# A change to a kernel

A Trainium2 kernel in Tile for eight cores. Each change is traced through the code before it is run; then its result is given, and at the end why.

## The inputs

From the reference program:

~~~python
kernel_name = 'mk_cond_resid_d1_seqx_r4_d36b50'
def setup_float32(seed: int=0):
    np.random.seed(seed)
    _w = jnp.asarray
    def _rec_inputs():
        import jax
        import jax.numpy as jnp
        _rk = jax.random.key(0)
        x = -0.0005207 + 1.001 * jax.random.normal(jax.random.fold_in(_rk, 1), (8, 512, 256), jnp.float32)
        _lenS = 512 - jax.random.randint(jax.random.fold_in(_rk, 7), (8,), 0, max(1, 512 // 4) + 1, jnp.int32)
        _lenS2 = 512 - jax.random.randint(jax.random.fold_in(_rk, 8), (8,), 0, max(1, 512 // 4) + 1, jnp.int32)
        fside_Bx8_0 = jax.random.uniform(jax.random.fold_in(_rk, 11), (8, 8), jnp.float32, 0.0, 0.556406)
        condB_sharedgateprob = jax.random.uniform(jax.random.fold_in(_rk, 12), (8,), jnp.float32, 0.0, 0.794948)
        return (x, fside_Bx8_0, condB_sharedgateprob)
    x, fside_Bx8_0, condB_sharedgateprob = _rec_inputs()
    def _L0_cond_setup():
        import jax, jax.numpy as jnp
        import numpy as np
        E, B, S, D, F = (8, 2, 256, 256, 1024)
        key = jax.random.key(0)
        ks = jax.random.split(key, 9)
        sc_d = 1.0 / np.sqrt(D)
        sc_f = 1.0 / np.sqrt(F)
        hidden_states = jax.random.normal(ks[0], (B, S, D), dtype=jnp.float32)
        gating_probs = jax.nn.softmax(jax.random.normal(ks[1], (B, E), dtype=jnp.float32), axis=-1)
        shared_gate_prob = jax.nn.sigmoid(jax.random.normal(ks[2], (B, 1), dtype=jnp.float32))
        Wg = jax.random.normal(ks[3], (E, D, F), dtype=jnp.float32) * sc_d
        Wu = jax.random.normal(ks[4], (E, D, F), dtype=jnp.float32) * sc_d
        Wd = jax.random.normal(ks[5], (E, F, D), dtype=jnp.float32) * sc_f
        Sg = jax.random.normal(ks[6], (D, F), dtype=jnp.float32) * sc_d
        Su = jax.random.normal(ks[7], (D, F), dtype=jnp.float32) * sc_d
        Sd = jax.random.normal(ks[8], (F, D), dtype=jnp.float32) * sc_f
        return {'hidden_states': hidden_states, 'gating_probs': gating_probs, 'shared_gate_prob': shared_gate_prob, 'Wg': Wg, 'Wu': Wu, 'Wd': Wd, 'Sg': Sg, 'Su': Su, 'Sd': Sd}
    _L0_cond_all = _L0_cond_setup()
    _L0_cond_in = {k: v for k, v in _L0_cond_all.items() if k in ('Wg', 'Wu', 'Wd', 'Sg', 'Su', 'Sd')}
    del _L0_cond_all
    return {'x': x, 'fside_Bx8_0': fside_Bx8_0, 'condB_sharedgateprob': condB_sharedgateprob, 'L0_cond_Wg': _L0_cond_in['Wg'], 'L0_cond_Wu': _L0_cond_in['Wu'], 'L0_cond_Wd': _L0_cond_in['Wd'], 'L0_cond_Sg': _L0_cond_in['Sg'], 'L0_cond_Su': _L0_cond_in['Su'], 'L0_cond_Sd': _L0_cond_in['Sd']}
def setup_inputs():
    return {k: jnp.asarray(v).astype(jnp.bfloat16) for k, v in setup_float32(0).items()}
~~~

## The kernel

This version passes the check below.

~~~python
from concourse import bass, mybir
from concourse.libnrt import PhysicalAddress, get_dma_mask_from_physical, logical_to_physical_core_id
from concourse.masks import make_identity
BF = mybir.dt.bfloat16
F32 = mybir.dt.float32
ACT = mybir.ActivationFunctionType
ALU = mybir.AluOpType
PE = mybir.EngineType.PE
POOL = mybir.EngineType.Pool
SP = mybir.EngineType.SP
AX = ("core_a", "core_b", "hbm")
NE = 9
NDEFER = 3
N_WARM = 8
def input_shard_spec():
    return {
        "x": (AX, None, None),
        "fside_Bx8_0": (AX, None),
        "condB_sharedgateprob": (AX,),
    }
def kernel(tc, ins, outs):
    nc = tc.nc
    x = ins["x"]
    Wg, Wu, Wd = ins["L0_cond_Wg"], ins["L0_cond_Wu"], ins["L0_cond_Wd"]
    Sg, Su, Sd = ins["L0_cond_Sg"], ins["L0_cond_Su"], ins["L0_cond_Sd"]
    out = outs[0]
    with (
        tc.sbuf_pool(name="const", bufs=1) as cpool,
        tc.sbuf_pool(name="wts", bufs=1) as wpool,
        tc.sbuf_pool(name="work", bufs=4) as work,
        tc.sbuf_pool(name="hp", bufs=8 * NDEFER + 5) as hp,
        tc.psum_pool(name="ps_o", bufs=1) as ps_o,
        tc.psum_pool(name="ps_gu", bufs=3) as ps_gu,
    ):
        warm = cpool.tile([128, 256], BF, name="warm")
        nc.vector.memset(warm[:], 0.5)
        x_sb = cpool.tile([128, 4, 256], BF, name="x_sb")
        for hf in range(2):
            nc.sync.dma_start(out=x_sb[:, 2 * hf:2 * hf + 2, :],
                              in_=x[0, hf * 256:(hf + 1) * 256, :].rearrange("(c p) d -> p c d", p=128))
        ident = cpool.tile([128, 128], BF, name="ident")
        make_identity(nc, ident[:])
        tbl = cpool.tile([128, 1], BF, name="tbl")
        nc.scalar.activation(tbl[:], warm[:, 0:1], ACT.Silu)
        gb = cpool.tile([128, 9], BF, name="gb")
        wg, wu, wd = [], [], []
        for e in range(NE):
            g_src = (Wg[e] if e < 8 else Sg[:, :]).rearrange("(k p) f -> p k f", p=128)
            u_src = (Wu[e] if e < 8 else Su[:, :]).rearrange("(k p) f -> p k f", p=128)
            d_src = (Wd[e] if e < 8 else Sd[:, :]).rearrange("(c p) d -> p c d", p=128)
            cuts = [(0, 2), (2, 4), (4, 8)] if e == 0 else [(0, 8)]
            gm, um, dm = {}, {}, {}
            for lo, hi in cuts:
                tg = wpool.tile([128, 2, (hi - lo) * 128], BF, name=f"wg{e}_{lo}")
                tu = wpool.tile([128, 2, (hi - lo) * 128], BF, name=f"wu{e}_{lo}")
                td = wpool.tile([128, hi - lo, 256], BF, name=f"wd{e}_{lo}")
                nc.sync.dma_start(out=tg[:], in_=g_src[:, :, lo * 128:hi * 128])
                nc.sync.dma_start(out=tu[:], in_=u_src[:, :, lo * 128:hi * 128])
                if e == 0 and lo == 0:
                    nc.sync.dma_start(out=gb[:, 0:8], in_=ins["fside_Bx8_0"][:, :].to_broadcast([128, 8]))
                    nc.sync.dma_start(out=gb[:, 8:9], in_=ins["condB_sharedgateprob"][:].unsqueeze(1).to_broadcast([128, 1]))
                nc.sync.dma_start(out=td[:], in_=d_src[:, lo:hi, :])
                for c in range(lo, hi):
                    gm[c] = (tg, (c - lo) * 128)
                    um[c] = (tu, (c - lo) * 128)
                    dm[c] = (td, c - lo)
            wg.append(gm)
            wu.append(um)
            wd.append(dm)
        coef = cpool.tile([128, 9], F32, name="coef")
        om = cpool.tile([128, 1], F32, name="om")
        nc.gpsimd.tensor_copy(out=coef[:, 8:9], in_=gb[:, 8:9])
        nc.gpsimd.tensor_scalar(out=om[:], in0=gb[:, 8:9], scalar1=-1.0, scalar2=1.0, op0=ALU.mult, op1=ALU.add)
        nc.gpsimd.tensor_scalar(out=coef[:, 0:8], in0=gb[:, 0:8], scalar1=om[:, 0:1], scalar2=None, op0=ALU.mult)
        mine = [cpool.tile([128, 256], BF, name=f"mine{s}") for s in range(4)]
        every = [cpool.tile([128, 8, 256], BF, name=f"every{s}") for s in range(4)]
        xT = [cpool.tile([128, 512], BF, name=f"xT{k}") for k in range(2)]
        po = [ps_o.tile([128, 2, 256], F32, name=f"po{i}") for i in range(2)]
        def down(e, c, h, s, first, last):
            nc.tensor.matmul(po[s % 2][:, s // 2, :], lhsT=h[:, s * 128:(s + 1) * 128], rhs=wd[e][c][0][:, wd[e][c][1], :],
                             start=first and s < 2, stop=last, skip_group_check=True)
        with (
            tc.manual_schedule(engines={PE}),
            tc.collective(replica_groups=[list(range(8))], shared_outs=[t[:] for t in every], sems=4) as cc,
        ):
            pw = ps_gu.tile([128, 256], F32, name="pw", tag="u")
            for i in range(N_WARM):
                nc.tensor.matmul(pw[:], lhsT=warm[:, 0:128], rhs=warm[:], start=True, stop=True)
            for hf in range(2):
                for k in range(2):
                    pt = ps_gu.tile([128, 256], BF, name="pt", tag="g" if k == 0 else "u")
                    for c in range(2):
                        nc.tensor.transpose(pt[:, c * 128:(c + 1) * 128], x_sb[:, 2 * hf + c, k * 128:(k + 1) * 128], ident[:])
                    (nc.vector.tensor_copy if k == 0 else nc.scalar.copy)(out=xT[k][:, hf * 256:(hf + 1) * 256], in_=pt[:])
            def gate_up(p, w, c, halves):
                t, o = w[c]
                for i in range(halves):
                    n = 512 // halves
                    for k in range(2):
                        nc.tensor.matmul(p[:, i * n:(i + 1) * n], lhsT=t[:, k, o:o + 128], rhs=xT[k][:, i * n:(i + 1) * n],
                                         start=k == 0 and i == 0, stop=k == 1 and i == halves - 1, skip_group_check=halves > 1)
            pend = []
            hs = []
            n = 0
            for e in range(NE):
                for c in range(8):
                    pg = ps_gu.tile([128, 512], F32, name="pg", tag="g")
                    pu = ps_gu.tile([128, 512], F32, name="pu", tag="u")
                    gate_up(pg, wg[e], c, 2 if e == 0 and c == 0 else 1)
                    gate_up(pu, wu[e], c, 1)
                    sg = work.tile([128, 512], BF, name="sg")
                    nc.scalar.activation(sg[:], pg[:], ACT.Silu)
                    h = hp.tile([128, 512], BF, name="h")
                    nc.vector.scalar_tensor_tensor(out=h[:], in0=pu[:], scalar=coef[:, e:e + 1], in1=sg[:], op0=ALU.mult, op1=ALU.mult)
                    if e >= NE - NDEFER:
                        hs.append((e, c, h))
                    else:
                        pend.append((e, c, h))
                    if len(pend) > 2 or (e >= NE - NDEFER and pend):
                        pe_, pc_, ph_ = pend.pop(0)
                        for s in range(4):
                            down(pe_, pc_, ph_, s, first=n == 0, last=False)
                        n += 1
            for s in range(4):
                for i, (e, c, h) in enumerate(hs):
                    down(e, c, h, s, first=False, last=i == len(hs) - 1)
                nc.vector.tensor_tensor(out=mine[s][:], in0=po[s % 2][:, s // 2, :], in1=x_sb[:, s, :], op=ALU.add)
            for arm in tc.SwitchCoreId([POOL, SP]):
                rank = arm.logical % 8
                base = arm.logical - rank
                phys = [logical_to_physical_core_id(base + r, arm.node_id_4) for r in range(8)]
                dst = PhysicalAddress.from_phys(phys[0], node_id=arm.node_id_4)
                masks = [get_dma_mask_from_physical(phys[r], phys[0]) for r in range(8)]
                if rank == 0:
                    cc.wait_entry_barrier(synchronizes=[every[0][:]])
                    total = sum(bin(m).count("1") for m in masks[1:])
                    for s in range(4):
                        nc.sync.dma_start(out=out[0, s * 128:(s + 1) * 128, :], in_=mine[s][:])
                        cc.wait_inc(cc.sems[s], total, acquire=[every[s][:]])
                        nc.sync.dma_start(out=out[1:8, s * 128:(s + 1) * 128, :].rearrange("b p d -> p b d"), in_=every[s][:, 1:8, :])
                else:
                    for s in range(4):
                        cc.remote_dma(every[s][:, rank, :], mine[s][:], remote_sem=cc.sems[s],
                                      pid=dst.pnc, routing_id=dst.rid, dma_engine_mask=masks[rank])
~~~

## The check

Each version is built for the chip and then run in the instruction-level simulator with its race detector on. The run must end, and the outputs must be finite and agree with the reference within bounds. A version can fail by a data race, a semaphore race, a deadlock, NaN or inf, wrong values, a read of memory that it has not written, or a refusal by the build. The simulator fills memory that was never written with NaN and refuses most reads of bytes that still belong to an earlier tile. Tile gives a tile its slot at its first write; tiles of one tag take their slots in the order in which the code first writes them, while other ready work may be reordered; a deadlock over slots is found when the kernel is built.

## Change 1, to the kernel above

~~~diff
--- before.py
+++ after.py
@@ -10,7 +10,10 @@
 SP = mybir.EngineType.SP
 AX = ("core_a", "core_b", "hbm")
 NE = 9
-NDEFER = 3
+PLAIN0 = 2
+PLAIN1 = 12
+RESERVE = 2
+LAG = 5
 N_WARM = 8
 def input_shard_spec():
     return {
@@ -28,9 +31,11 @@
         tc.sbuf_pool(name="const", bufs=1) as cpool,
         tc.sbuf_pool(name="wts", bufs=1) as wpool,
         tc.sbuf_pool(name="work", bufs=4) as work,
-        tc.sbuf_pool(name="hp", bufs=8 * NDEFER + 5) as hp,
+        tc.sbuf_pool(name="tp", bufs=3) as tp,
+        tc.sbuf_pool(name="hp", bufs=13) as hp,
+        tc.sbuf_pool(name="sp", bufs=9) as sp,
         tc.psum_pool(name="ps_o", bufs=1) as ps_o,
-        tc.psum_pool(name="ps_gu", bufs=3) as ps_gu,
+        tc.psum_pool(name="ps_gu", bufs=2) as ps_gu,
     ):
         warm = cpool.tile([128, 256], BF, name="warm")
         nc.vector.memset(warm[:], 0.5)
@@ -49,24 +54,23 @@
             u_src = (Wu[e] if e < 8 else Su[:, :]).rearrange("(k p) f -> p k f", p=128)
             d_src = (Wd[e] if e < 8 else Sd[:, :]).rearrange("(c p) d -> p c d", p=128)
             cuts = [(0, 2), (2, 4), (4, 8)] if e == 0 else [(0, 8)]
-            gm, um, dm = {}, {}, {}
+            gm, um = {}, {}
             for lo, hi in cuts:
                 tg = wpool.tile([128, 2, (hi - lo) * 128], BF, name=f"wg{e}_{lo}")
                 tu = wpool.tile([128, 2, (hi - lo) * 128], BF, name=f"wu{e}_{lo}")
-                td = wpool.tile([128, hi - lo, 256], BF, name=f"wd{e}_{lo}")
                 nc.sync.dma_start(out=tg[:], in_=g_src[:, :, lo * 128:hi * 128])
                 nc.sync.dma_start(out=tu[:], in_=u_src[:, :, lo * 128:hi * 128])
                 if e == 0 and lo == 0:
                     nc.sync.dma_start(out=gb[:, 0:8], in_=ins["fside_Bx8_0"][:, :].to_broadcast([128, 8]))
                     nc.sync.dma_start(out=gb[:, 8:9], in_=ins["condB_sharedgateprob"][:].unsqueeze(1).to_broadcast([128, 1]))
-                nc.sync.dma_start(out=td[:], in_=d_src[:, lo:hi, :])
                 for c in range(lo, hi):
                     gm[c] = (tg, (c - lo) * 128)
                     um[c] = (tu, (c - lo) * 128)
-                    dm[c] = (td, c - lo)
+            td = wpool.tile([128, 8, 256], BF, name=f"wd{e}")
+            nc.sync.dma_start(out=td[:], in_=d_src)
             wg.append(gm)
             wu.append(um)
-            wd.append(dm)
+            wd.append(td)
         coef = cpool.tile([128, 9], F32, name="coef")
         om = cpool.tile([128, 1], F32, name="om")
         nc.gpsimd.tensor_copy(out=coef[:, 8:9], in_=gb[:, 8:9])
@@ -75,10 +79,40 @@
         mine = [cpool.tile([128, 256], BF, name=f"mine{s}") for s in range(4)]
         every = [cpool.tile([128, 8, 256], BF, name=f"every{s}") for s in range(4)]
         xT = [cpool.tile([128, 512], BF, name=f"xT{k}") for k in range(2)]
-        po = [ps_o.tile([128, 2, 256], F32, name=f"po{i}") for i in range(2)]
-        def down(e, c, h, s, first, last):
-            nc.tensor.matmul(po[s % 2][:, s // 2, :], lhsT=h[:, s * 128:(s + 1) * 128], rhs=wd[e][c][0][:, wd[e][c][1], :],
-                             start=first and s < 2, stop=last, skip_group_check=True)
+        pb = [ps_o.tile([128, 2, 256], F32, name=f"pb{i}") for i in range(4)]
+        acc = cpool.tile([128, 4, 256], F32, name="acc")
+        def prod(i):
+            return pb[i // 2][:, i % 2, :]
+        def strassen_ops(hq, sq, tt, q, wt, sub):
+            lo = sub * 128
+            A11, A12, A22 = hq[:, 0, lo:lo + 128], hq[:, 1, lo:lo + 128], hq[:, 1, 256 + lo:384 + lo]
+            B11, B21, B22 = wt[:, 2 * q, 0:128], wt[:, 2 * q + 1, 0:128], wt[:, 2 * q + 1, 128:256]
+            S1, S2, S3, S4 = (sq[:, i, lo:lo + 128] for i in range(4))
+            T1, T2, T3, T4 = (tt[:, i, q, :] for i in range(4))
+            prods = [(0, A11, B11), (1, A12, B21), (3, A22, T4), (4, S1, T1), (5, S2, T2), (6, S3, T3), (2, S4, B22)]
+            return [(prod(p)[:, lo:lo + 128], p // 2, a, b) for p, a, b in prods]
+        opened = set()
+        def issue(ops, last):
+            for dst, bank, a, b in ops:
+                nc.tensor.matmul(dst, lhsT=a, rhs=b, start=bank not in opened, stop=last, skip_group_check=True)
+                opened.add(bank)
+        def finish_strassen(sub):
+            P = [prod(i)[:, sub * 128:(sub + 1) * 128] for i in range(7)]
+            lo, hi = sub, 2 + sub
+            t1, u2, u3, u4 = (cpool.tile([128, 128], F32, name=f"tmp{sub}_{i}")[:] for i in range(4))
+            def blk(t, s, j):
+                return t[:, s, j * 128:(j + 1) * 128]
+            add = nc.vector.tensor_tensor
+            nc.scalar.copy(out=t1, in_=P[0])
+            add(out=blk(acc, lo, 0), in0=P[1], in1=blk(x_sb, lo, 0), op=ALU.add)
+            add(out=u2, in0=P[5], in1=t1, op=ALU.add)
+            add(out=blk(acc, lo, 1), in0=P[2], in1=blk(x_sb, lo, 1), op=ALU.add)
+            add(out=u4, in0=P[4], in1=u2, op=ALU.add)
+            add(out=u3, in0=P[6], in1=u2, op=ALU.add)
+            add(out=blk(acc, hi, 0), in0=blk(x_sb, hi, 0), in1=P[3], op=ALU.subtract)
+            add(out=blk(acc, hi, 1), in0=P[4], in1=blk(x_sb, hi, 1), op=ALU.add)
+            for s, j, v in ((lo, 0, t1), (lo, 1, u4), (hi, 0, u3), (hi, 1, u3)):
+                nc.gpsimd.tensor_tensor(out=blk(acc, s, j), in0=blk(acc, s, j), in1=v, op=ALU.add)
         with (
             tc.manual_schedule(engines={PE}),
             tc.collective(replica_groups=[list(range(8))], shared_outs=[t[:] for t in every], sems=4) as cc,
@@ -99,10 +133,30 @@
                     for k in range(2):
                         nc.tensor.matmul(p[:, i * n:(i + 1) * n], lhsT=t[:, k, o:o + 128], rhs=xT[k][:, i * n:(i + 1) * n],
                                          start=k == 0 and i == 0, stop=k == 1 and i == halves - 1, skip_group_check=halves > 1)
-            pend = []
-            hs = []
-            n = 0
+            n_pairs = NE * 4
+            last = (n_pairs - PLAIN0 // 2, n_pairs - PLAIN1 // 2)
+            todo = [[], []]
+            done = [0, 0]
+            chunks = []
+            def step(sub, n):
+                while n > 0 and todo[sub]:
+                    ops = todo[sub][0][:n]
+                    issue(ops, done[sub] == last[sub] - 1)
+                    n -= len(ops)
+                    todo[sub][0] = todo[sub][0][len(ops):]
+                    if not todo[sub][0]:
+                        todo[sub].pop(0)
+                        done[sub] += 1
+                        if done[sub] == last[sub]:
+                            finish_strassen(sub)
             for e in range(NE):
+                tt = tp.tile([128, 4, 4, 128], BF, name="tt")
+                wv = wd[e][:].rearrange("p (q j) (n d) -> p q j n d", j=2, n=2)
+                B11, B12, B21, B22 = wv[:, :, 0, 0, :], wv[:, :, 0, 1, :], wv[:, :, 1, 0, :], wv[:, :, 1, 1, :]
+                nc.gpsimd.tensor_tensor(out=tt[:, 0], in0=B12, in1=B11, op=ALU.subtract)
+                nc.gpsimd.tensor_tensor(out=tt[:, 1], in0=B22, in1=tt[:, 0], op=ALU.subtract)
+                nc.gpsimd.tensor_tensor(out=tt[:, 2], in0=B22, in1=B12, op=ALU.subtract)
+                nc.gpsimd.tensor_tensor(out=tt[:, 3], in0=tt[:, 1], in1=B21, op=ALU.subtract)
                 for c in range(8):
                     pg = ps_gu.tile([128, 512], F32, name="pg", tag="g")
                     pu = ps_gu.tile([128, 512], F32, name="pu", tag="u")
@@ -110,21 +164,42 @@
                     gate_up(pu, wu[e], c, 1)
                     sg = work.tile([128, 512], BF, name="sg")
                     nc.scalar.activation(sg[:], pg[:], ACT.Silu)
-                    h = hp.tile([128, 512], BF, name="h")
-                    nc.vector.scalar_tensor_tensor(out=h[:], in0=pu[:], scalar=coef[:, e:e + 1], in1=sg[:], op0=ALU.mult, op1=ALU.mult)
-                    if e >= NE - NDEFER:
-                        hs.append((e, c, h))
-                    else:
-                        pend.append((e, c, h))
-                    if len(pend) > 2 or (e >= NE - NDEFER and pend):
-                        pe_, pc_, ph_ = pend.pop(0)
-                        for s in range(4):
-                            down(pe_, pc_, ph_, s, first=n == 0, last=False)
-                        n += 1
-            for s in range(4):
-                for i, (e, c, h) in enumerate(hs):
-                    down(e, c, h, s, first=False, last=i == len(hs) - 1)
-                nc.vector.tensor_tensor(out=mine[s][:], in0=po[s % 2][:, s // 2, :], in1=x_sb[:, s, :], op=ALU.add)
+                    if c % 2 == 0:
+                        hq = hp.tile([128, 2, 512], BF, name="hq")
+                    nc.vector.scalar_tensor_tensor(out=hq[:, c % 2, :], in0=pu[:], scalar=coef[:, e:e + 1], in1=sg[:], op0=ALU.mult, op1=ALU.mult)
+                    chunks.append((e, c, hq))
+                    pair = e * 4 + c // 2
+                    if c % 2 == 1 and pair < last[0]:
+                        w = 256 if pair < last[1] else 128
+                        sq = sp.tile([128, 4, 256], BF, name="sq")
+                        A11, A21 = hq[:, 0, 0:w], hq[:, 0, 256:256 + w]
+                        A12, A22 = hq[:, 1, 0:w], hq[:, 1, 256:256 + w]
+                        nc.vector.tensor_tensor(out=sq[:, 0, 0:w], in0=A21, in1=A22, op=ALU.add)
+                        nc.vector.tensor_tensor(out=sq[:, 1, 0:w], in0=sq[:, 0, 0:w], in1=A11, op=ALU.subtract)
+                        nc.vector.tensor_tensor(out=sq[:, 2, 0:w], in0=A11, in1=A21, op=ALU.subtract)
+                        nc.vector.tensor_tensor(out=sq[:, 3, 0:w], in0=A12, in1=sq[:, 1, 0:w], op=ALU.subtract)
+                        for sub in range(2):
+                            if pair < last[sub]:
+                                todo[sub].append(strassen_ops(hq, sq, tt, c // 2, wd[e], sub))
+                    if len(todo[0]) > 3:
+                        step(0, 4 - c % 2)
+                    if len(todo[1]) > LAG:
+                        step(1, 4 - c % 2)
+            def plain(s, n):
+                bank = ps_gu.tile([128, 256], F32, name=f"fin{s}", tag="g" if s < 2 else "u")
+                for i, (e, c, hq) in enumerate(chunks[-n:]):
+                    nc.tensor.matmul(bank[:], lhsT=hq[:, c % 2, s * 128:(s + 1) * 128], rhs=wd[e][:, c, :],
+                                     start=i == 0, stop=i == n - 1)
+                nc.vector.tensor_tensor(out=mine[s][:], in0=bank[:], in1=acc[:, s, :], op=ALU.add)
+            order = [0, 2, 1, 3]
+            step(0, 7 * n_pairs)
+            step(1, 7 * (len(todo[1]) - RESERVE))
+            plain(0, PLAIN0)
+            step(1, 7 * RESERVE)
+            plain(2, PLAIN0)
+            plain(1, PLAIN1)
+            plain(3, PLAIN1)
+            assert done == list(last)
             for arm in tc.SwitchCoreId([POOL, SP]):
                 rank = arm.logical % 8
                 base = arm.logical - rank
@@ -134,11 +209,11 @@
                 if rank == 0:
                     cc.wait_entry_barrier(synchronizes=[every[0][:]])
                     total = sum(bin(m).count("1") for m in masks[1:])
-                    for s in range(4):
+                    for s in order:
                         nc.sync.dma_start(out=out[0, s * 128:(s + 1) * 128, :], in_=mine[s][:])
                         cc.wait_inc(cc.sems[s], total, acquire=[every[s][:]])
                         nc.sync.dma_start(out=out[1:8, s * 128:(s + 1) * 128, :].rearrange("b p d -> p b d"), in_=every[s][:, 1:8, :])
                 else:
-                    for s in range(4):
+                    for s in order:
                         cc.remote_dma(every[s][:, rank, :], mine[s][:], remote_sem=cc.sems[s],
                                       pid=dst.pnc, routing_id=dst.rid, dma_engine_mask=masks[rank])
~~~

### Trace

1. The diff in order.
- Constants: `NDEFER` goes; `PLAIN0`, `PLAIN1`, `RESERVE`, `LAG` arrive.
- Pools: `tp` 3, `hp` 13, `sp` 9, `ps_gu` from 3 to 2 per tag.
- Weights: `wd` becomes one tile per expert.
- `po` becomes four banks `pb`; `acc`, `strassen_ops`, `issue`, `finish_strassen` are new.
- Loop: `step`, GpSimd `tt`, pair tiles `hq`, Vector `sq`, two queues `todo`.
- Tail: `plain` with `fin{s}` in tags g and u, then `order` for the sends.

2. Space. PSUM: each `pb` is 2*256*4 = 2048 bytes, one bank, so four banks; tags g and u take two each, four more. Eight of eight.
SBUF per partition: weights 9*12288 = 110592; const about 31600 (`every` 16384, `acc` 4096, eight `tmp` 4096, `x_sb`, `mine`, `xT` 2048 each, small tiles); `tp` 12288; `hp` 26624; `sp` 18432; `work` 4096. The total is about 203600 of the roughly 212900 that the Trainium skill's SBUF page leaves usable. It fits.

3. Does the algebra hold? The code gives S1=A21+A22, S2=S1-A11, S3=A11-A21, S4=A12-S2; T1=B12-B11, T2=B22-T1, T3=B22-B12, T4=T2-B21. `prods` maps index 0=A11·B11, 1=A12·B21, 2=S4·B22, 3=A22·T4, 4=S1·T1, 5=S2·T2, 6=S3·T3.
In `finish_strassen`, u2=P[5]+P[0], u4=P[4]+u2, u3=P[6]+u2. The blocks are P1+P0, P2+u4, u3-P3 and u3+P4, each plus x. Expanding the first column: u3-P3 gives A21·B11+A22·B21, the right block. This is the Winograd form with matching signs.

4. Do the indices agree? `wv` splits c into (q j), so B11 is chunk 2q, columns 0 to 127, the same as `wt[:, 2 * q, 0:128]`. A11 is chunk 0 of the pair, tokens `lo` to `lo+127`; A21 and A22 start at 256. Sub 0 therefore produces token blocks 0 and 2, and sub 1 blocks 1 and 3, matching `lo, hi = sub, 2 + sub`. `plain(0)` and `plain(2)` use `PLAIN0`, the others `PLAIN1`. Consistent.

5. Coverage. n_pairs is 36, so `last` is (35, 30). Sub 0 handles pairs 0..34 and `chunks[-2:]` is pair 35. Sub 1 handles 0..29 and `chunks[-12:]` is pairs 30..35. Each chunk is counted once. For pairs 30..34, w=128 and only sub 0 reads `sq`, columns 0..127; the unwritten half is never read.

6. Can a `start` clear another product's bits? The first three operations are products 0, 1, 3: bank 0 starts, product 1 does not, bank 1 starts. Then 4 starts bank 2, 5 does not, 6 starts bank 3, and 2 goes to bank 1 without start. Sub 1 finds all banks opened. Per the Trainium skill's PSUM page, the first start clears the whole bank's bits and later matmuls overwrite clear columns, then add. The columns are disjoint: (i%2)*256 + sub*128. All 128 output partitions are written. The sums are right.

7. Queue trips. Sub 1: pair 5 makes the length 6 at odd c, so 3 operations go; the next even c issues 4 and pops pair 0, leaving 5. After pair 29 the queue is 24..29, and the following even c leaves 25..29, length 5, not above `LAG`. The tail: `step(1, 21)` does three pairs, `step(1, 14)` the other two, and `finish_strassen(1)` fires. Sub 0 keeps three pairs after each even c; after pair 34 three remain, and `step(0, 252)` finishes them. `done` becomes [35, 30], so the assertion holds.

8. Do nine `sq` slots suffice? The tightest trip is pair 34, at e=8, c=5. Sub 1 holds 25..29, five tiles. Sub 0: after pair 33 it holds 30..33, the step at c=3 issues 3 operations and c=4 issues 4, finishing pair 30. Sub 0 then holds 31, 32, 33. With the new tile, 5+3+1 = 9. A slot taken from the free pool is the one pair 30 leaves, and pair 30's matmuls come earlier in PE order. A fixed rotation would instead ask for pair 25's slot, whose matmuls come later on PE; but slots are allocated from a free pool, so that cycle does not form. It is exact, with no spare.

9. The other slots. `hq`: at pair 35 the live ones are 25..35, eleven of thirteen. `tt`: at the top of expert e, queued pairs reach back at most to 4e-6, inside expert e-2, so expert e-3's tile is finished; three suffice. `sg` has four slots and is consumed by the Vector multiply two steps behind at most. `pg` and `pu` with two slots wait for chunk c-2's readers, which depend only on earlier PE work. The first tiles `pw` and `pt` are evacuated or finished before. `fin0`, `fin2`, `fin1`, `fin3` alternate tags g, u, g, u and follow the last `pg` and `pu`.

10. Can readers of `pb` collide with PE? `finish_strassen(0)` comes before the remaining sub 1 matmuls into the same banks, and `nc.scalar.copy` of P[0] shares bank 0 with the Vector read of P[1]. These are tracked tile accesses, ordered per bank across engines, Scalar against Vector included. Those waits point back to earlier work, so no cycle arises.

11. Operand rules. Each Vector add takes one PSUM input; `x_sb` minus P[3] has it as `in1`. GpSimd touches only `tt`, `wd`, `acc` and temporaries, all SBUF, which meets the Trainium skill's PSUM ban for it. Its chained operations carry tracked dependencies between them. `acc` is first written by the Vector add, then updated by GpSimd, then read in `plain`. The `tmp` names are distinct per sub.

12. Sends. Both ranks' loops use `order`, with one semaphore per s; each semaphore still receives the same total. `every[0]` is still first after the entry barrier. Nothing else moves.

13. Precision. S and T are rounded to bf16, up to three or four times in a chain, while products and the combination stay fp32. The residual x is added in fp32. The error grows by a small factor on the expert part, which small coefficients scale down. This remains the soft spot for values.

14. Forecast: no certain fault was found. The riskiest new access is the first write of pair 34's `sq` at exactly nine live tiles, closed by the `step(0, 4 - c % 2)` at c=4 that finishes pair 30. The version should pass, with rounding and the exact slot count as the remaining doubts.

Verdict before the run: it passes the check (chance of passing: 80 in 100).

### Result

The version passed the check.

## Why change 1 passed

A near version deadlocked:

~~~text
concourse.bass_interp.DeadlockException: Deadlock detected!
Tile tt_1429 (needed by I-1430, InstTensorTensor from kernel.py::156) is waiting for a slot of tag 'tt' (without tag= or offset=, a tile's tag is its name) of pool 'tp' (bufs=2); all of that tag's slots are held by tt_1125, tt_1282.
If the tiles on a line above must be live at the same time, raise bufs= for their tag or give some of them another tag.
Core 0, ins I-1431, InstTensorTensor from kernel.py::157 deadlocked waiting for instruction I-1430, InstTensorTensor from kernel.py::156 to complete in instruction I-1431
[cut]
~~~

From that version to this one:

~~~diff
--- before.py
+++ after.py
@@ -32,5 +32,5 @@
         tc.sbuf_pool(name="wts", bufs=1) as wpool,
         tc.sbuf_pool(name="work", bufs=4) as work,
-        tc.sbuf_pool(name="tp", bufs=2) as tp,
+        tc.sbuf_pool(name="tp", bufs=3) as tp,
         tc.sbuf_pool(name="hp", bufs=13) as hp,
         tc.sbuf_pool(name="sp", bufs=9) as sp,
~~~

Expert 8's `tt` tile is the tight place. After pair 29 the sub 1 queue stops at 25..29, because `len(todo[1]) > LAG` is no longer true. Pairs 25, 26 and 27 belong to expert 6 and still read its `tt`, but their sub 1 matmuls are issued only by the tail's `step(1, 7 * (len(todo[1]) - RESERVE))`. Before that line, `step(0, 7 * n_pairs)` issues sub 0 of pairs 32 to 34, which read expert 8's `tt`. PE is under `manual_schedule`, so it keeps this order.

With `bufs=2`, experts 6 and 7 hold both slots. Expert 8's first GpSimd write waits for expert 6's tile, whose last readers stand behind PE matmuls that need expert 8's tile: a cycle. `bufs=3` lets 6, 7 and 8 live together, and expert 5's pairs 20 to 23 are done by then.

The message states the wait: `tt_1429` needs a slot held by `tt_1125` and `tt_1282`. The message numbers no expert, but the code shows that these are experts 8, 6 and 7: with two slots only expert 8's tile meets such a cycle. The id gaps agree: 157, then 147, and expert 7 issues 18 sub 1 operations where expert 6 issues 28. The slot rule comes from the section on the check and from the message, the order from the code.

On a chip. No chip run of this version is shown, and a pass in the simulator leaves that open.

The trace in hindsight. Step 9 decided it, with the right conclusion for `tp`, but not by tracing the tail order that makes a third slot necessary.

Step 9 is false in "queued pairs reach back at most to 4e-6": at e=8 the queue starts at pair 25, which is 4e-7. It still lies in expert 6, so three slots suffice.

Step 8 is incomplete in "The tightest trip is pair 34": pair 33 also has nine live `sq` tiles (25..29, 30, 31, 32, 33). Pair 34 is the first that needs a slot out of rotation.

Step 11 leaves out `gb`, `coef` and `om`, which GpSimd also touches; they lie in SBUF too, so its conclusion stands.

The pass shows that nine `sq` slots suffice and, for these inputs, settles the rounding doubt of step 13.

To carry over. When deferred work queues on a fixed-order engine stop draining before the tail, count each tag's slots by the last reader in issue order, including the tail, and look for a newer tile's reader ahead of an older tile's last reader.
